# A change to a kernel

A Trainium2 kernel in raw Bass. Each change is traced through the code before it is run; then its result is given, and at the end why.

## The inputs

The reference program's inputs, by name, type and shape:

~~~text
L0_attn_a_x: float32 [4, 1024, 256]
L0_attn_a_norm_w: float32 [256]
L0_attn_a_in_proj_w: float32 [1024, 256]
L0_attn_a_conv_w: float32 [512, 1, 4]
L0_attn_a_conv_b: float32 [512]
L0_attn_a_x_proj_w: float32 [48, 512]
L0_attn_a_dt_proj_w: float32 [512, 16]
L0_attn_a_dt_proj_b: float32 [512]
L0_attn_a_A_log: float32 [512, 16]
L0_attn_a_D_param: float32 [512]
L0_attn_a_out_proj_w: float32 [256, 512]
L0_attn_b_wq: float32 [256, 256]
L0_attn_b_wk: float32 [256, 256]
L0_attn_b_wv: float32 [256, 256]
L0_attn_b_wo: float32 [256, 256]
L0_attn_b_Aq: float32 [256, 8]
L0_attn_b_Bq: float32 [8, 256]
L0_attn_b_Av: float32 [256, 8]
L0_attn_b_Bv: float32 [8, 256]
L0_ffn_fast_b: float32 [16, 16]
L0_ffn_w_fc: float32 [1024, 256]
L0_ffn_w_proj: float32 [256, 1024]
L0_ffn_u: float32 [1024, 16]
L0_ffn_v: float32 [16, 256]
L0_ffn_gate: float32 []
L1_attn_a_W_qkv: float32 [768, 256]
L1_attn_a_b_qkv: float32 [768]
L1_attn_b_ln1_w: float32 [256]
L1_attn_b_ln1_b: float32 [256]
L1_attn_b_q_w: float32 [256, 256]
L1_attn_b_q_b: float32 [256]
L1_attn_b_k_w: float32 [256, 256]
L1_attn_b_k_b: float32 [256]
L1_attn_b_v_w: float32 [256, 256]
L1_attn_b_v_b: float32 [256]
L1_attn_b_o_w: float32 [256, 256]
L1_attn_b_o_b: float32 [256]
L1_attn_b_ln2_w: float32 [256]
L1_attn_b_ln2_b: float32 [256]
L1_attn_b_fc_w: float32 [1024, 256]
L1_attn_b_fc_b: float32 [1024]
L1_attn_b_proj_w: float32 [256, 1024]
L1_attn_b_proj_b: float32 [256]
L1_ffn_gate_w: float32 [256, 8]
L1_ffn_gate_bias: float32 [8]
L1_ffn_w_gate: float32 [8, 256, 128]
L1_ffn_w_up: float32 [8, 256, 128]
L1_ffn_w_down: float32 [8, 128, 256]
L1_ffn_sw_gate: float32 [256, 256]
L1_ffn_sw_up: float32 [256, 256]
L1_ffn_sw_down: float32 [256, 256]
~~~

## The kernel

This version passes the check below. Parts that the changes do not touch are left out, as marked.

~~~python
from contextlib import ExitStack
import numpy as np
import concourse.bass as bass
from concourse import mybir
from concourse.alu_op_type import AluOpType as ALU
F32 = mybir.dt.float32
BF16 = mybir.dt.bfloat16
ACT = mybir.ActivationFunctionType
AX = mybir.AxisListType
P = 128
B, L, D = 4, 1024, 256
T = B * L
TILES = T // P
GT = 4
G = TILES // GT
GN = GT * P
KD = D // P
EPS = 1e-5
HID = 1024
HB = HID // P
class Ctx:
# ... lines 22 to 24 left out
        self.ident = self.keep("ident", [P, P])
        self.prepared = {}
        self.x_loaded = [nc.alloc_semaphore(f"x_loaded{i}") for i in range(3)]
    def keep(self, name, shape, dt=F32):
        return self.stack.enter_context(self.nc.sbuf_tensor(name, shape, dt))
# ... lines 30 to 33 left out
class Local:
# ... lines 35 to 45 left out
    def sb(self, name, shape, dt=F32):
        return self.stack.enter_context(self.nc.sbuf_tensor(f"{self.stage}_{name}", shape, dt))
    def ps(self, name, shape, dt=F32):
        return self.stack.enter_context(self.nc.psum_tensor(f"{self.stage}_{name}", shape, dt))
    def sem(self, name):
        self.sems.append(self.nc.alloc_semaphore(f"{self.stage}_{name}"))
        return self.sems[-1]
class Norm:
# ... lines 54 to 56 left out
        self.mv = s.sb("moments", [P, GT, 2])
        self.ve = s.sb("var_eps", [P, GT])
        self.rstd = s.sb("rstd", [P, GT])
        self.half = s.sb("minus_half", [P, GT])
# ... lines 61 to 73 left out
    def moments(self, dve, g):
        for j in range(GT):
            dve.bn_stats(self.st[:, j, :], self.c.x_tile(self.tile(g, j))).then_inc(self.stats_ready, 1)
        dve.wait_ge(self.stats_ready, g * GT + GT)
        dve.sem_inc(self.stats_seen, 1)
        for j in range(GT):
            dve.bn_aggr(self.mv[:, j, :], self.st[:, j, :]).then_inc(self.moments_ready, 1)
    def pool_prologue(self, pool):
        pool.memset(self.half[:, :], -0.5).then_inc(self.half_ready, 1)
        pool.memset(self.eps[:, :], EPS).then_inc(self.half_ready, 1)
        pool.wait_ge(self.half_ready, 2)
    def power(self, pool, g):
# ... lines 86 to 88 left out
        pool.tensor_tensor(self.rstd[:, :], self.ve[:, :], self.half[:, :], ALU.pow).then_inc(self.rstd_ready, 1)
    def normalise(self, dve, g, first=False):
        dve.wait_ge(self.rstd_ready, g + 1)
        if not first:
            dve.wait_ge(self.xn_used, g)
        for j in range(GT):
            dve.tensor_scalar(self.xn[:, j, :], self.c.x_tile(self.tile(g, j)), self.mv[:, j, 0:1],
                              self.rstd[:, j:j + 1], ALU.subtract, ALU.mult).then_inc(self.xn_ready, 1)
    def transposes(self, pe, g, first=False):
        pe.wait_ge(self.xn_ready, g * GT + GT)
        if not first:
            pe.wait_ge(self.xT_ready, g * KD)
        for k in range(KD):
            for j in range(GT):
                mm = pe.transpose(self.trp[:, k, j * P:(j + 1) * P], self.xn[:, j, k * P:(k + 1) * P],
                                  self.c.ident[:, :])
        mm.then_inc(self.xn_used, 1)
    def copy_out(self, act, g, gemms_done=None, count=None):
        act.wait_ge(self.xn_used, g + 1)
        if gemms_done is not None:
            act.wait_ge(gemms_done, count)
        for k in range(KD):
            act.copy(self.xT[:, k, :], self.trp[:, k, :]).then_inc(self.xT_ready, 1)
class TwiceNorm(Norm):
# ... lines 113 to 121 left out
    def power(self, pool, g):
# ... lines 123 to 130 left out
        pool.tensor_tensor(self.r2[:, :], self.v2e[:, :], self.half[:, :], ALU.pow).then_inc(self.r2_ready, 1)
    def normalise(self, dve, g, z_of, first=False):
        dve.wait_ge(self.rstd_ready, g + 1)
        for j in range(GT):
            dve.tensor_scalar(z_of(j), self.c.x_tile(self.tile(g, j)), self.mv[:, j, 0:1],
                              self.rstd[:, j:j + 1], ALU.subtract, ALU.mult).then_inc(self.z_ready, 1)
        dve.wait_ge(self.r2_ready, g + 1)
        if not first:
            dve.wait_ge(self.xn_used, g)
        for j in range(GT):
            dve.wait_ge(self.z_ready, g * GT + j + 1)
            dve.tensor_scalar(self.xn[:, j, :], z_of(j), self.r2[:, j:j + 1], None, ALU.mult).then_inc(self.xn_ready, 1)
# ... lines 143 to 152 left out
def stage_mamba(c):
    nc = c.nc
    bc = nc.dram_tensor("mamba_bc", (2 * NS, T), F32, kind="Internal").ap()
    with Local(c, "mamba") as s:
        banks = s.ps("banks", [P, 8, 512])
        norm = TwiceNorm(c, s, trp=banks[:, 6:8, :])
# ... lines 159 to 184 left out
        S = {n: s.sem(n) for n in names.split()}
        START = {"z_added": 2, "relu_ready": 1, "bc_stored": 16, "h_ready": AHEAD, "hc_ready": AHEAD, "hc_used": CB,
                 "skip_ready": CB, "yg_ready": CB, "out_used": 4, "out_filled": 2, "delta_ready": CB}
        def sem(n):
            return S[n]
# ... lines 190 to 195 left out
        with nc.Block() as block:
            @block.sync
            def _(sp):
# ... lines 199 to 207 left out
                def store(g):
                    sp.wait_ge(sem("xd_ready"), g + 1)
                    sp.dma_start(bc[:, bass.ds(g * GN, GN)], xd[DTR:XD, :]).then_inc(sem("bc_stored"), 16)
                def loads(g, after):
                    sp.wait_ge(sem("bc_stored"), g * 16 + 16 + START["bc_stored"])
                    for st in range(NS):
# ... lines 214 to 216 left out
                        sp.dma_start(bcs[:, st % 4, :, :], src.to_broadcast((P, 2, GN))).then_inc(sem(f"bc_loaded{st % 4}"), 16)
# ... lines 218 to 222 left out
            def _(pe):
                def front(g, n):
                    if n == 5:
                        pe.wait_ge(sem("relu_ready"), g * CB + 1)
# ... lines 227 to 266 left out
                def group(g, v, before, after):
                    for n in range(N):
                        sums(g, n)
                        if before and n in OUT_AT:
                            output(g - 1, 1 - v, OUT_AT.index(n))
                        if after:
                            front(g + 1, n)
                            front_end(g + 1, 1 - v, n)
# ... lines 275 to 286 left out
            def _(pool):
                norm.pool_prologue(pool)
                def inputs(g, v, n):
# ... lines 290 to 296 left out
                    pool.wait_ge(sem("h_ready"), g * N + n + 1 + AHEAD - CB)
                    pool.tensor_tensor(dBu[:, k, :], du[:, v, k, :], bcs[:, st % 4, 0, :], ALU.mult).then_inc(sem("dBu_ready"), 1)
                def group(g, v, before, after):
                    for n in range(N):
                        inputs(g, v, n)
                        if after and n == 4:
                            norm.power(pool, g + 1)
                        if after and n in (14, 18):
                            add_z(g + 1, (n - 14) // 4)
# ... lines 306 to 315 left out
            def _(act):
                def front(g, v, n, first=False):
                    if n == 9:
                        norm.copy_out(act, g, *(() if first else (sem("hp_filled"), g * 8)))
                    if n in COPY_AT:
# ... lines 321 to 323 left out
                        act.copy(xi[:, i, PAD:PAD + GN], banks[:, FB[i], :]).then_inc(sem("hp_used"), 1)
# ... lines 325 to 333 left out
                    if n == 44:
                        act.wait_ge(sem("xp_filled"), g + 1)
                        act.wait_ge(sem("bc_stored"), g * 16 + 16)
                        act.copy(xd[0:XD, :], banks[0:XD, 6, :]).then_inc(sem("xd_ready"), 1)
                    if 50 <= n < 54:
# ... lines 339 to 345 left out
                        act.activation(delta[:, v, k, :], banks[:, FB[(k + 1) % 4], :], ACT.Relu, bias=chan[:, k, 5:6])\
                           .then_inc(sem("relu_ready"), 1)
                    if n == 54:
                        for k in range(CB):
                            act.wait_ge(sem("abs_ready"), g * CB + k + 1)
                            act.activation(ex[:, k, :], ex[:, k, :], ACT.Exp, scale=-1.0).then_inc(sem("exp_ready"), 1)
# ... lines 352 to 355 left out
                def decay(g, v, n):
# ... lines 357 to 359 left out
                    act.wait_ge(sem("h_ready"), g * N + n + 1)
                    act.activation(dA[:, n % AHEAD, :], delta[:, v, k, :], ACT.Exp, scale=a_neg[:, k, st:st + 1])\
                       .then_inc(sem("dA_ready"), 1)
                def group(g, v, before, after):
                    for n in range(N):
                        decay(g, v, n)
                        if after:
                            front(g + 1, 1 - v, n)
# ... lines 368 to 372 left out
                group_loop(act, group)
            @block.vector
            def _(dve):
                STEPS = TAPS - 1
                def front(g, v, n, first=False):
                    if n == 0:
                        norm.moments(dve, g)
                    if n == 2:
# ... lines 381 to 384 left out
                        else:
                            dve.tensor_copy(xi[:, :, 0:PAD], xi[:, :, GN:GN + PAD]).then_inc(sem("carry_ready"), 1)
                    if n == 3:
                        dve.wait_ge(sem("z_added"), g * 2 + 2)
                        norm.normalise(dve, g, lambda j: zt[:, j, :], first=first)
                    for k, j in ((k, n - CONV_AT[k]) for k in range(CB) if CONV_AT[k] <= n < CONV_AT[k] + TAPS):
                        src = xi[:, k, j:j + GN]
# ... lines 392 to 397 left out
                        else:
                            dve.wait_ge(sem("conv_step"), (g * CB + k) * STEPS + j)
                            ins = dve.scalar_tensor_tensor(u[:, v, k, :], src, chan[:, k, j:j + 1], u[:, v, k, :],
# ... lines 401 to 406 left out
                def scan(g, v, n):
# ... lines 408 to 415 left out
                    dve.tensor_tensor_scan(h[:, n % AHEAD, :], dA[:, n % AHEAD, :], dBu[:, k, :],
                                           0.0 if v == 0 else h_end[:, st, k:k + 1], ALU.mult, ALU.add).then_inc(sem("h_ready"), 1)
                def times_c(g, n):
                    st, k = n // CB, n % CB
                    dve.wait_ge(sem("h_ready"), g * N + n + 1 + START["h_ready"])
                    dve.wait_ge(sem("hc_used"), g * N + n + 1)
                    dve.tensor_tensor(hc[:, k, :], h[:, n % AHEAD, :], bcs[:, st % 4, 1, :], ALU.mult).then_inc(sem("hc_ready"), 1)
                def keep_end(g, st):
                    dve.wait_ge(sem("h_ready"), g * N + st * CB + CB + START["h_ready"])
                    at = (st % 2) * CB
                    dve.tensor_copy(h_end[:, st, :], h[:, at:at + CB, GN - 1]).then_inc(sem("h_end_ready"), 1)
# ... lines 427 to 434 left out
                def add(g, i):
                    dve.wait_ge(sem("out_filled"), g * 2 + i + 1 + START["out_filled"])
                    at = c.x_pair(g * 2 + i)
                    dve.tensor_tensor(at, banks[:, 4 + i, :], at, ALU.add).then_inc(sem("out_used"), 1)
                def group(g, v, before, after):
# ... lines 440 to 456 left out
                for n in ("z_added", "relu_ready", "h_ready", "hc_ready", "hc_used", "skip_ready", "yg_ready", "out_used",
# ... lines 458 to 461 left out
                dve.wait_ge(sem("loaded"), 16 * 7)
                for k in range(KD):
                    dve.tensor_scalar(win[:, k, :], win[:, k, :], nw[:, k:k + 1], None, ALU.mult).then_inc(sem("w_ready"), 1)
                dve.wait_ge(sem("a_ready"), 1)
                dve.tensor_scalar(a_neg[:, :, :], a_log[:, :, :], -1.0, None, ALU.mult).then_inc(sem("a_ready"), 1)
                dve.wait_ge(c.x_loaded[0], 16)
                for n in range(N):
                    front(0, 0, n, first=True)
                dve.wait_ge(c.x_loaded[1], 16 * B)
                group_loop(dve, group)
                skip(G - 1, 1)
                for k in range(CB):
                    gate(G - 1, 1, k)
                for i in range(2):
                    add(G - 1, i)
RANK = 16
# ... lines 478 to 485 stand in the diff
        scale = s.sb("scale", [P, HB + KD])
        half = s.sb("half", [P, HB + KD])
        nhalf = s.sb("nhalf", [P, HB + KD])
        hi = s.sb("hi", [P, (HB + KD), HID])
        uT = s.sb("uT", [RANK, HID])
        fb = s.sb("fb", [RANK, RANK])
# ... lines 492 to 502 stand in the diff
            @block.sync
            def _(sp):
                sp.dma_start(wfc[:, :, :], c.ins["w_fc"].rearrange("(b p) d -> p b d", p=P)).then_inc(loaded, 16)
                sp.dma_start(wpr[:, :, :], c.ins["w_proj"].rearrange("(b p) d -> p b d", p=P)).then_inc(loaded, 16)
                sp.dma_start(uT[:, :], c.ins["uT"]).then_inc(small_loaded, 16)
                sp.dma_start(fb[:, :], c.ins["fast_b"]).then_inc(small_loaded, 16)
                sp.dma_start(v[:, :], c.ins["v"]).then_inc(small_loaded, 16)
                sp.dma_start(gate[:, :], c.ins["gate"].to_broadcast((RANK, 1))).then_inc(small_loaded, 16)
# ... lines 511 to 517 stand in the diff
                    done += last - first
                    dve.wait_ge(step, done)
                    at = slice(first, last)
                    dve.tensor_scalar(scale[:, at], scale[:, at], 1.0 / n, EPS, ALU.mult, ALU.max).then_inc(step, 1)
                    dve.wait_ge(step, done + 1)
                    dve.tensor_scalar(half[:, at], scale[:, at], 0.5, None, ALU.mult).then_inc(step, 1)
                    dve.tensor_scalar(nhalf[:, at], scale[:, at], -0.5, None, ALU.mult).then_inc(step, 1)
                    done += 3
# ... lines 526 to 544 stand in the diff
                for n in range(2):
                    mm = pe.matmul(pu[:, n, :], fb[:, :], uT[:, n * 512:(n + 1) * 512], start=True, stop=True)
                mm.then_inc(uf_ready, 1)
                pe.wait_ge(uf_scaled, 1)
                pe.wait_ge(tern_ready, HB)
                for k in range(KD):
                    for n in range(2):
                        for b in range(4):
                            pe.matmul(pw[:, 2 * k + n, b * P:(b + 1) * P], wfc[:, 4 * n + b, k * P:(k + 1) * P],
                                      c.ident[:, :], start=(b == 0), stop=False, skip_group_check=True)
                        mm = pe.matmul(pw[:, 2 * k + n, :], v[:, k * P:(k + 1) * P], ufT[:, n * 512:(n + 1) * 512],
                                       start=False, stop=True, skip_group_check=True)
                        mm.then_inc(tr_ready, 1)
                pe.wait_ge(tern_ready, HB + KD)
                for b in range(0, HB, 2):
                    pe.wait_ge(tr_used, b // 2 + 1)
                    for i in range(2):
                        for k in range(KD):
# ... lines 563 to 568 stand in the diff
                    act.wait_ge(tr_ready, i + 1)
                    act.copy(w1T[:, i // 2, (i % 2) * 512:(i % 2 + 1) * 512], pw[:, i, :]).then_inc(tr_used, 1)
# ... lines 571 to 619 stand in the diff
                norm.power(pool, 0)
                with pool.Fori(1, G) as g:
# ... lines 622 to 664 stand in the diff
KS = PARTS * AD
KM = KS + 2
Q_TILES = L // P
CHUNKS = 12
HG = 4
VP = 32
ST = 3
LORA_SCALE = 4.0
LORA_R = 8
def stage_attn(c):
    nc = c.nc
    with Local(c, "attn") as s:
        banks = s.ps("banks", [P, 8, 512])
        norm = Norm(c, s, trp=banks[:, 0:2, :])
        w = s.sb("w", [P, KD, 3 * D])
        wo = s.sb("wo", [P, KD, D])
# ... lines 681 to 702 left out
        oT = (s.sb("oT", [P, KD, GN]), rb[:, :, :, :].rearrange("p a h d -> p (a h d)").rearrange("p (k n) -> p k n", k=KD))
        names = ("loaded lora_filled w_ready qkv_filled qp_used roped r_ready p1_ready r1_ready p2_ready p3_ready dup_ready "
                 "stT_filled evac_act evac_dve sa_filled sa_used max_ready part_ready m_ready mt_filled mt_copied "
                 "m_loaded st_filled exp_ready pv_done vh_ready ov_ready ot_filled rec_ready o_used oT_filled oT_ready y_ready y_used consts zeroed parts_seen")
        S = {n: s.sem(n) for n in names.split()}
        def sem(n):
            return S[n]
        START = {"qp_used": 2, "p3_ready": 2, "r_ready": 2, "r1_ready": 2, "evac_act": 1, "evac_dve": 1, "sa_used": 2,
                 "exp_ready": ST + 2 * CHUNKS, "pv_done": ST + HG * CHUNKS, "vh_ready": 1, "ov_ready": 2, "ot_filled": 2,
                 "mt_copied": 1, "m_loaded": 16, "o_used": 1, "oT_ready": 1, "y_used": 1}
# ... lines 713 to 716 left out
        STEPS = [(kt, half, max(kt * P, half * 512), (half + 1) * 512 - max(kt * P, half * 512))
                 for kt in range(Q_TILES) for half in range(kt // GT, 2)]
        A_CHUNKS = [(qt, half, at, size) for qt in reversed(range(Q_TILES)) for half, (at, size) in enumerate(chunks(qt))]
        def head_loop(engine, body):
            body(0, 0, 0)
            with engine.Fori(0, HG - 1) as hh:
                for j in range(1, HG):
                    body(hh * HG + j, hh, j)
                body(hh * HG + HG, hh + 1, 0)
            for h in range(AH - HG + 1, AH):
                body(h, h // HG, h % HG)
        with nc.Block() as block:
            @block.sync
            def _(sp):
# ... lines 731 to 739 left out
                with sp.Fori(0, B) as b:
                    with sp.Fori(0, AH) as h:
# ... lines 742 to 744 left out
            def _(pe):
                def project(b, t):
                    at, j = 2 + 2 * (t % 2), t % GT
                    pe.wait_ge(sem("qp_used"), b * Q_TILES + t + 1)
                    for n, size, bank in ((0, 512, at), (512, 256, at + 1)):
                        for k in range(KD):
                            mm = pe.matmul(banks[:, bank, 0:size], norm.xT[:, k, j * P:(j + 1) * P], w[:, k, n:n + size],
# ... lines 752 to 767 left out
                def scores_q(b, h, i):
                    qt, half, at, size = A_CHUNKS[i]
                    pe.wait_ge(sem("sa_used"), (b * AH + h) * CHUNKS + i + 1)
                    diag = at + size == (qt + 1) * P
                    mm = pe.matmul(banks[:, i % 2, 0:size], qT[0:KS, bass.ds(h, 1), qt * P:(qt + 1) * P],
                                   kT[0:KS, bass.ds(h, 1), at:at + size], start=True, stop=not diag, skip_group_check=True)
                    if diag:
                        mm = pe.matmul(banks[:, i % 2, size - P:size], causal[:, 2, :], causal[:, 0, :],
                                       start=False, stop=True, skip_group_check=True)
                    mm.then_inc(sem("sa_filled"), 1)
                def scores_k(b, h, i):
                    H = b * AH + h
                    kt, _, at, size = STEPS[i]
# ... lines 781 to 783 left out
                    diag = at == kt * P
                    mm = pe.matmul(banks[:, 2 + i % ST, 0:size], kT[:, bass.ds(h, 1), kt * P:(kt + 1) * P],
                                   qT[:, bass.ds(h, 1), at:at + size], start=True, stop=not diag, skip_group_check=True)
                    if diag:
# ... lines 788 to 790 left out
                def values(b, h, hg, j, i, before=0):
                    kt, half, at, size = STEPS[i]
# ... lines 793 to 796 left out
                    if kt == 0 and j == 0:
                        pe.wait_ge(sem("ov_ready"), b * (2 * AH // HG) + hg * 2 + half + 1)
                    pe.matmul(banks[j * VP:(j + 1) * VP, 6 + half, at - half * 512:at - half * 512 + size], vh[:, j, kt, :],
                              probs[:, i % ST, 0:size], start=(kt == 0), stop=(at == kt * P and (kt + 1) % GT == 0),
# ... lines 801 to 807 left out
                def turn(b, hg, u, copied):
# ... lines 809 to 812 left out
                    for n in range(GT):
                        mm = pe.transpose(banks[:, 5, n * P:(n + 1) * P], ov[:, (u * GT + n) * P:(u * GT + n + 1) * P],
                                          c.ident[:, :])
                    mm.then_inc(sem("ot_filled"), 1)
                def body(b, h, hg, j):
# ... lines 818 to 842 left out
                with pe.Fori(0, B) as b:
# ... lines 844 to 846 left out
                    pe.wait_ge(sem("y_used"), b * 2 + 1)
# ... lines 848 to 882 left out
                    for u in range(2):
# ... lines 884 to 888 left out
                        mm.then_inc(sem("y_ready"), 1)
# ... lines 890 to 926 left out
            def _(act):
                def evac(b, t, i):
# ... lines 929 to 931 left out
                    act.copy(dst, bf[6 + i % 2][0:rows, :, :]).then_inc(sem("evac_act"), 1)
                def first_part(b, t):
# ... lines 934 to 937 left out
                    act.copy(stk[:, t % 4, :, 0:AD], r[:, t % 2]).then_inc(sem("p1_ready"), 1)
                def second_part(b, t):
                    act.wait_ge(sem("r1_ready"), b * Q_TILES + t + 3)
                    act.copy(stk[:, t % 4, :, 4 * AD:5 * AD], r1[:, t % 2]).then_inc(sem("p2_ready"), 1)
                def exps(b, h, i):
                    H = b * AH + h
                    size = STEPS[i][3]
# ... lines 945 to 948 left out
                def copy_max(b, h):
# ... lines 950 to 952 left out
                    act.copy(nmT[:, :], bf[5][0:2 * Q_TILES, 0, :]).then_inc(sem("mt_copied"), 1)
                def copy_sums(b, hg, u):
# ... lines 955 to 957 left out
                    act.copy(ov[:, u * 512:(u + 1) * 512], banks[:, 6 + u, :]).then_inc(sem("ov_ready"), 1)
                def body(b, h, hg, j):
                    peeled = isinstance(h, int)
                    for i in range(CHUNKS):
                        exps(b, h, i)
                        if i == 1 and j == 0 and not (peeled and h == 0):
                            copy_sums(b, hg - 1, 1)
                        if i == 4 and not (peeled and h == AH - 1):
                            copy_max(b, h + 1)
                        if i == 9 and j == HG - 1:
                            copy_sums(b, hg, 0)
# ... lines 969 to 971 left out
                act.copy(causal[:, :, :], causal32[:, :, :]).then_inc(sem("consts"), 1)
                with act.Fori(0, B) as b:
                    for t in range(LAST):
                        if t < Q_TILES:
                            if t == 0:
                                norm.copy_out(act, b * 2)
                            if t == GT - 1:
                                norm.copy_out(act, b * 2 + 1, sem("qkv_filled"), b * Q_TILES + GT)
# ... lines 980 to 991 left out
                    for u in range(2):
                        act.wait_ge(sem("oT_filled"), b * 2 + u + 1)
                        for k in range(KD):
                            act.copy(oT[u][:, k, :], banks[:, 6 * u + k, :]).then_inc(sem("oT_ready"), 1)
            @block.vector
            def _(dve):
                def rotate(b, t):
# ... lines 999 to 1007 left out
                    for e in range(2):
                        last = dve.tensor_tensor(rb2[:, :, :, e], qk2[:, :, :, 1 - e],
                                                 sn[:, :, e].unsqueeze(1).to_broadcast((P, 2 * AH, AD // 2)), ALU.mult)
                    last.then_inc(sem("roped"), 1)
# ... lines 1012 to 1015 left out
                def remainder(b, t):
                    dve.wait_ge(sem("p1_ready"), b * Q_TILES + t + 1)
                    dve.wait_ge(sem("p3_ready"), b * Q_TILES + t + 1)
                    dve.tensor_tensor(r1[:, t % 2], r[:, t % 2], stk[:, t % 4, :, 0:AD], ALU.subtract).then_inc(sem("r1_ready"), 1)
# ... lines 1020 to 1031 left out
                def chunk_max(b, h, slot, i):
                    qt, half, _, size = A_CHUNKS[i]
# ... lines 1034 to 1036 left out
                def head_max(b, h, slot):
# ... lines 1038 to 1043 left out
                    dve.tensor_tensor(nmb[:, slot, 1, :], nm[:, slot, :], nmb[:, slot, 0, :], ALU.subtract).then_inc(sem("m_ready"), 1)
                def normalise(b, hg, u):
                    R = b * (2 * AH // HG) + hg * 2 + u
                    dve.wait_ge(sem("ot_filled"), R + 1 + START["ot_filled"])
                    oo = banks[:, 5, :].rearrange("p (q j d) -> p q j d", j=HG, d=VP)
                    dve.reciprocal(rec[:, u, :, :], oo[:, :, :, AD]).then_inc(sem("rec_ready"), 1)
                    dve.wait_ge(sem("rec_ready"), R + 1)
                    for n in range(GT):
                        last = dve.tensor_tensor(o[:, u * GT + n, bass.ds(hg * (HG * AD), HG * AD)].rearrange("p (j d) -> p j d", d=AD),
                                                 oo[:, n, :, 0:AD],
                                                 rec[:, u, n, :].unsqueeze(2).to_broadcast((P, HG, AD)), ALU.mult)
                    last.then_inc(sem("o_used"), 1)
                def body(b, h, hg, j):
                    peeled = isinstance(h, int)
                    for i in range(CHUNKS):
                        if not (peeled and h >= AH - 2):
                            chunk_max(b, h + 2, j % 2, i)
                        if j == 0 and not (peeled and h == 0) and i in (6, 10):
                            normalise(b, hg - 1, (i - 6) // 4)
                    if not (peeled and h >= AH - 2):
                        head_max(b, h + 2, j % 2)
# ... lines 1065 to 1077 left out
                def sequence(b, last=False):
# ... lines 1079 to 1098 left out
                    for u in range(2):
                        dve.wait_ge(sem("y_ready"), b * 2 + u + 1)
                        at = c.x[:, bass.ds((b * 2 + u) * GT * D, GT * D)]
                        dve.tensor_tensor(at, banks[:, 2 + 2 * u:4 + 2 * u, :].rearrange("p a n -> p (a n)"), at, ALU.add)\
                           .then_inc(sem("y_used"), 1)
# ... lines 1104 to 1108 left out
NH, HDIM = 16, 16
SEQ = B
LIN_SCALE = HDIM ** -0.5 * SEQ ** -0.5
def stage_lin(c):
    nc = c.nc
    with Local(c, "lin") as s:
        norm = Norm(c, s, tile=lambda g, j: j * G + g)
# ... lines 1116 to 1122 left out
        yp = s.ps("yp", [P, SEQ, D])
        loaded, qkv_filled, qkv_copied, biased = s.sem("loaded"), s.sem("qkv_filled"), s.sem("qkv_copied"), s.sem("biased")
        suffix_ready, qk_ready, score_ready = s.sem("suffix_ready"), s.sem("qk_ready"), s.sem("score_ready")
        pv_ready, y_ready, y_used = s.sem("pv_ready"), s.sem("y_ready"), s.sem("y_used")
# ... lines 1127 to 1136 left out
        with nc.Block() as block:
# ... lines 1138 to 1143 left out
            def _(pe):
# ... lines 1145 to 1153 left out
                def sums(g, first=False):
                    for q in range(SEQ):
                        pe.wait_ge(pv_ready, g * SEQ + q + 1 + PV)
                        if q % 2 == 0 and not first:
                            pe.wait_ge(y_used, g * 2 - 1 + q // 2)
# ... lines 1159 to 1161 left out
                        if q % 2 == 1:
                            mm.then_inc(y_ready, 1)
# ... lines 1164 to 1166 left out
                def group(g, slot, before, after, after2):
                    if after:
                        norm.transposes(pe, g + 1)
                        project(g + 1)
                    sums(g, first=not before)
                walk(pe, group)
            @block.gpsimd
            def _(pool):
# ... lines 1175 to 1186 left out
                def group(g, slot, before, after, after2):
                    if after2:
                        norm.power(pool, g + 2)
                    if after:
                        bias_and_suffix(g + 1, 1 - slot)
# ... lines 1192 to 1197 left out
            def _(act):
                def group(g, slot, before, after, after2):
                    if before:
                        norm.copy_out(act, g, qkv_filled, g * SEQ)
                    else:
                        norm.copy_out(act, g)
                    act.wait_ge(pv_ready, g * SEQ + SEQ)
                    for j in range(SEQ):
                        act.wait_ge(qkv_filled, g * SEQ + j + 1)
                        act.copy(qkv[:, slot, j, :, :].rearrange("p a n -> p (a n)"), qp[:, j % 2, 0:3 * D]).then_inc(qkv_copied, 1)
# ... lines 1208 to 1210 left out
            def _(dve):
# ... lines 1212 to 1224 left out
                def products(g, slot, first=False):
                    dve.wait_ge(score_ready, g * SEQ + SEQ)
                    if not first:
                        dve.wait_ge(y_ready, g * 2)
                    for q in range(SEQ):
                        for t in range(SEQ):
                            last = dve.tensor_tensor(pv[:, q, t * D:(t + 1) * D].rearrange("p (h d) -> p h d", d=HDIM),
# ... lines 1232 to 1234 left out
                        last.then_inc(pv_ready, 1)
                def add(g):
                    for i in range(2):
                        dve.wait_ge(y_ready, g * 2 + i + 1)
                        at = x4[:, 2 * i:2 * i + 2, bass.ds(g * D, D)]
                        dve.scalar_tensor_tensor(at, yp[:, 2 * i:2 * i + 2, :], LIN_SCALE, at, ALU.mult,
                                                 ALU.add).then_inc(y_used, 1)
                def group(g, slot, before, after, after2):
                    if after2:
                        norm.moments(dve, g + 2)
                    scores(g, slot, first=not before)
                    if after2:
                        norm.normalise(dve, g + 2)
                    products(g, slot, first=not before)
                    if before:
                        add(g - 1)
# ... lines 1251 to 1258 left out
EG = 4
SB_ = 2
MB = E + SB_
ROUTED_SCALE = 2.5
# ... lines 1263 to 1279 left out
def stage_moe(c, name, out=None):
    nc = c.nc
    wg, wu, wd, wr, bias, below, w_loaded = (c.prepared["moe"][n] for n in ("wg", "wu", "wd", "wr", "bias", "below", "loaded"))
    with Local(c, name) as s:
        norm = Norm(c, s)
# ... lines 1285 to 1287 left out
        pair = s.sb("pair", [P, GT, EG])
# ... lines 1289 to 1297 left out
        hp = s.ps("hp", [P, 4, GN])
        yp = s.ps("yp", [P, GT, D])
# ... lines 1300 to 1303 left out
        h_ready, y_ready, y_used = s.sem("h_ready"), s.sem("y_ready"), s.sem("y_used")
        STEPS = 18
        stored = s.sem("stored")
        with nc.Block() as block:
            if out is not None:
                @block.sync
                def _(sp):
                    def store(g, b, v):
                        sp.wait_ge(y_used, g * 2 + 2)
# ... lines 1313 to 1326 left out
            def _(pe):
                def transposes(g, first=False):
                    if not first:
                        pe.wait_ge(h_ready, g * MB - SB_)
                    norm.transposes(pe, g, first)
# ... lines 1332 to 1340 left out
                def broadcast(g, e):
                    if e == 0:
                        pe.wait_ge(w_ready, g + 1)
                    if e >= 2:
                        pe.wait_ge(h_ready, g * MB + e - 1)
# ... lines 1346 to 1362 left out
                def down(g, first=False):
                    pe.wait_ge(h_ready, g * MB + MB)
                    for j in range(GT):
                        if j % 2 == 0 and not first:
                            pe.wait_ge(y_used, g * 2 - 1 + j // 2)
                        for b in range(MB):
                            mm = pe.matmul(yp[:, j, :], h[:, b, j * P:(j + 1) * P], wd[:, b, :],
                                           start=(b == 0), stop=(b == MB - 1))
                        if j % 2 == 1:
                            mm.then_inc(y_ready, 1)
# ... lines 1373 to 1387 left out
            def _(act):
                def group(g, first=False):
# ... lines 1390 to 1407 left out
            def _(dve):
                def ranks(g, n, values, at):
# ... lines 1410 to 1417 left out
                    for j in range(GT):
                        last = dve.tensor_tensor(b_[:, j], b_[:, j], tri[:, j], ALU.mult)
# ... lines 1420 to 1425 left out
                def gate(g):
                    def step(ins, n):
# ... lines 1428 to 1444 left out
                    for j in range(GT):
                        last = dve.tensor_scalar(w[:, j, :], tmp[:, j, :], wsum[:, j:j + 1], ROUTED_SCALE, ALU.mult, ALU.mult)
                    last.then_inc(w_ready, 1)
                def blocks(g, first=False, last=False):
                    for b in range(MB):
# ... lines 1450 to 1454 left out
                        up = hp[:, 2 * (b % 2) + 1, :]
# ... lines 1456 to 1466 left out
                def add(g):
                    for i in range(2):
                        dve.wait_ge(y_ready, g * 2 + i + 1)
                        at = c.x_pair(g * 2 + i)
                        dve.tensor_tensor(at, yp[:, 2 * i:2 * i + 2, :].rearrange("p a n -> p (a n)"), at,
                                          ALU.add).then_inc(y_used, 1)
# ... lines 1473 to 1487 left out
MH, MD = 16, 16
# ... lines 1489 to 1496 left out
        norm = TwiceNorm(c, s)
# ... lines 1498 to 1615 left out
def mix_heads(c, scr, scr_o, stored_o, qz, cleared, fw):
    nc = c.nc
    with Local(c, "mixB") as s:
# ... lines 1619 to 1642 left out
        with nc.Block() as block:
            @block.sync
            def _(sp):
# ... lines 1646 to 1656 left out
                def diagonal(block_):
                    step = P + MD
# ... lines 1659 to 1677 left out
            def _(pe):
# ... lines 1679 to 1685 left out
                def half(n, slot, first=False):
# ... lines 1687 to 1725 left out
            def _(act):
                def half(n, slot, first=False):
# ... lines 1728 to 1742 left out
            def _(dve):
                def normalise(n, slot, i, early):
                    dve.wait_ge(pv_done, n * QH + (i + 1) * (QH // 2))
                    if i == 0 and not early:
                        dve.wait_ge(stored_o, (n - 1) * 16)
                    o = op[:, i, 0:OB * (MD + 1)].rearrange("p (a d) -> p a d", d=MD + 1)
                    dve.reciprocal(rec[:, slot, i * OB:(i + 1) * OB], o[:, :, MD]).then_inc(rec_ready, 1)
                    dve.wait_ge(rec_ready, n * 2 + i + 1)
                    dve.tensor_tensor(oh[:, slot, i * OB:(i + 1) * OB, :], o[:, :, 0:MD],
                                      rec[:, slot, i * OB:(i + 1) * OB].unsqueeze(2).to_broadcast((P, OB, MD)),
                                      ALU.mult).then_inc(o_ready, 1)
                def half(n, slot, first=False, early=False):
# ... lines 1755 to 1765 left out
                for slot in range(2):
                    last = dve.memset(ve[:, slot, :, MD:MD + 1], 1.0)
# ... lines 1768 to 1773 left out
def mix_finish(c, z, scr_o, fw):
    nc = c.nc
    with Local(c, "mixC") as s:
        norm = Norm(c, s)
# ... lines 1778 to 1783 left out
        hp = s.ps("hp", [P, 4, GN])
        yp = s.ps("yp", [P, GT, D])
# ... lines 1786 to 1788 left out
        h_filled, h_ready, y_ready, y_used = s.sem("h_filled"), s.sem("h_ready"), s.sem("y_ready"), s.sem("y_used")
# ... lines 1790 to 1792 left out
        with nc.Block() as block:
# ... lines 1794 to 1809 left out
            def _(pe):
# ... lines 1811 to 1830 left out
                def group(g, first=False, last=False):
# ... lines 1832 to 1873 left out
            def _(act):
# ... lines 1875 to 1880 left out
                def group(g, first=False, last=False):
                    if first:
                        norm.copy_out(act, g)
                    else:
                        norm.copy_out(act, g, h_filled, g * HB)
                    for b in range(HB):
                        if b == 2 and not last:
                            turned(g + 1)
                        act.wait_ge(h_filled, g * HB + b + 1)
                        if b == 0 and not first:
                            act.wait_ge(y_ready, g * 2)
                        act.activation(h[:, b, :], hp[:, b % 4, :], ACT.Gelu, bias=fcb[:, b:b + 1]).then_inc(h_ready, 1)
# ... lines 1893 to 1925 left out
                def add(g):
                    dve.wait_ge(za_step, g * ZA + 4)
                    xg = c.x[:, bass.ds(g * GT * D, GT * D)]
                    xg3 = xg.rearrange("p (j d) -> p j d", d=D)
                    dve.tensor_tensor(xg3, xg3, pb[:, :].unsqueeze(1).to_broadcast((P, GT, D)), ALU.add).then_inc(xb_ready, 1)
                    dve.wait_ge(xb_ready, g + 1)
                    for i in range(2):
                        dve.wait_ge(y_ready, g * 2 + i + 1)
                        at = c.x_pair(g * 2 + i)
                        dve.tensor_tensor(at, flat(yp[:, 2 * i:2 * i + 2, :]), at, ALU.add).then_inc(y_used, 1)
# ... lines 1936 to 2041 left out
def kernel(**inputs):
# ... lines 2043 to 2046 left out
    for name, a in {**host_layouts(inputs), **host_constants()}.items():
        a = np.ascontiguousarray(a)
        arrays[f"in_{name}_dram"] = a
        ins[name] = nc.dram_tensor(f"in_{name}_dram", a.shape, mybir.dt.from_np(a.dtype), kind="ExternalInput").ap()
# ... lines 2051 to 2054 left out
~~~

## The check

Each version is built for the chip and then run in the instruction-level simulator with its race detector on. The run must end, and the outputs must be finite and agree with the reference within bounds. A version can fail by a data race, a semaphore race, a deadlock, NaN or inf, wrong values, a read of memory that it has not written, or a refusal by the build. The simulator fills memory that was never written with NaN and refuses most reads of bytes that still belong to an earlier tile. The race detector takes semaphore waits and drains, with what follows from them, as order. Queue order serves between TensorE's matmuls and transposes, except in the row-tile case below; on another engine it does not order a compute instruction's write after an earlier compute instruction's read, whatever the distance. It also counts as data races, when nothing orders them, two engines on one PSUM bank and 32-partition quadrant, reads included; two matmuls from different row tiles of one tiling mode into one bank and quadrant; and two Pool instructions in which different Q7 cores both read or both write the same 16 partitions, the cores being counted from each operand's start partition. A wait on an engine's compute instruction covers its earlier compute instructions. Most reads of SBUF or PSUM bytes last written under another tensor's name are refused, padding included.

## Change 1, to the kernel above

~~~diff
--- before.py
+++ after.py
@@ -478,8 +478,9 @@
 def prepare_ffn(c):
     nc = c.nc
     w1T = c.keep("ffn_w1T", [P, KD, HID])
-    w2T = c.keep("ffn_w2T", [P, HB, D])
-    c.prepared["ffn"] = (w1T, w2T)
+    w2T = c.keep("ffn_w2T", [P, HB, D], BF16)
+    w2s = c.keep("ffn_w2s", [P, 2, D])
+    c.prepared["ffn"] = (w1T, w2T, w2s)
     with Local(c, "ffnprep") as s:
         wfc = s.sb("wfc", [P, HB, D])
         wpr = s.sb("wpr", [P, KD, HID])
@@ -492,11 +493,15 @@
         v = s.sb("v", [RANK, D])
         gate = s.sb("gate", [RANK, 1])
         ufT = s.sb("ufT", [RANK, HID])
+        ones = s.sb("ones", [P, P])
+        diag = s.sb("diag", [P, KD, P])
+        psc = s.ps("psc", [P, D])
         pu = s.ps("pu", [RANK, 2, 512])
         pw = s.ps("pw", [P, 4, 512])
         loaded, small_loaded = s.sem("loaded"), s.sem("small_loaded")
         step, uf_ready, uf_scaled = s.sem("step"), s.sem("uf_ready"), s.sem("uf_scaled")
         tern_ready, tr_ready, tr_used = s.sem("tern_ready"), s.sem("tr_ready"), s.sem("tr_used")
+        diag_ready, scale_filled = s.sem("diag_ready"), s.sem("scale_filled")
         rows = [(wfc[:, b, :], hi[:, b, 0:D], D) for b in range(HB)] + \
                [(wpr[:, b, :], hi[:, HB + b, :], HID) for b in range(KD)]
         with nc.Block() as block:
@@ -511,7 +516,7 @@
             @block.vector
             def _(dve):
                 done = 0
-                def matrix(first, last, n):
+                def matrix(first, last, n, scaled):
                     nonlocal done
                     for i in range(first, last):
                         dve.tensor_reduce(scale[:, i:i + 1], rows[i][0], AX.X, ALU.add, apply_absolute_value=True).then_inc(step, 1)
@@ -526,19 +531,24 @@
                     dve.wait_ge(step, done)
                     for i in range(first, last):
                         w, up, _ = rows[i]
-                        dve.tensor_scalar(up, w, half[:, i:i + 1], scale[:, i:i + 1], ALU.is_gt, ALU.mult).then_inc(step, 1)
+                        size, times = (scale[:, i:i + 1], (ALU.mult,)) if scaled else (None, ())
+                        dve.tensor_scalar(up, w, half[:, i:i + 1], size, ALU.is_gt, *times).then_inc(step, 1)
                         dve.wait_ge(step, done + 1)
-                        dve.tensor_scalar(w, w, nhalf[:, i:i + 1], scale[:, i:i + 1], ALU.is_lt, ALU.mult).then_inc(step, 1)
+                        dve.tensor_scalar(w, w, nhalf[:, i:i + 1], size, ALU.is_lt, *times).then_inc(step, 1)
                         dve.wait_ge(step, done + 2)
                         done += 2
                         dve.tensor_tensor(w, up, w, ALU.subtract).then_inc(tern_ready, 1)
+                dve.memset(ones[:, :], 1.0).then_inc(diag_ready, 1)
                 dve.wait_ge(loaded, 32)
-                matrix(0, HB, D)
+                matrix(0, HB, D, True)
                 dve.wait_ge(uf_ready, 1)
                 dve.wait_ge(small_loaded, 64)
                 dve.tensor_scalar(ufT[:, :], pu[:, :, :].rearrange("p a n -> p (a n)"), gate[:, 0:1], None,
                                   ALU.mult).then_inc(uf_scaled, 1)
-                matrix(HB, HB + KD, HID)
+                matrix(HB, HB + KD, HID, False)
+                for k in range(KD):
+                    dve.tensor_scalar(diag[:, k, :], c.ident[:, :], scale[:, HB + k:HB + k + 1], None, ALU.mult)\
+                       .then_inc(diag_ready, 1)
             @block.tensor
             def _(pe):
                 pe.wait_ge(small_loaded, 64)
@@ -563,6 +573,10 @@
                             mm = pe.transpose(pw[:, b // 2, i * D + k * P:i * D + (k + 1) * P],
                                               wpr[:, k, (b + i) * P:(b + i + 1) * P], c.ident[:, :])
                     mm.then_inc(tr_ready, 1)
+                pe.wait_ge(diag_ready, 1 + KD)
+                for k in range(KD):
+                    mm = pe.matmul(psc[:, k * P:(k + 1) * P], ones[:, :], diag[:, k, :], start=True, stop=True)
+                mm.then_inc(scale_filled, 1)
             @block.scalar
             def _(act):
                 for i in range(4):
@@ -571,49 +585,74 @@
                 for i in range(4):
                     act.wait_ge(tr_ready, 5 + i)
                     act.copy(w2T[:, 2 * i:2 * i + 2, :].rearrange("p a n -> p (a n)"), pw[:, i, :]).then_inc(tr_used, 1)
+                act.wait_ge(scale_filled, 1)
+                for i in range(2):
+                    act.copy(w2s[:, i, :], psc[:, :]).then_inc(tr_used, 1)
+SP_ = 3
+HR = 4
 def stage_ffn(c, name):
     nc = c.nc
-    w1T, w2T = c.prepared["ffn"]
+    w1T, w2T, w2s = c.prepared["ffn"]
     with Local(c, name) as s:
         norm = Norm(c, s)
-        r = s.sb("relu", [P, 2, GN])
-        h = s.sb("h", [P, HB, GN])
+        r = s.sb("relu", [P, HR, GN])
+        h = s.sb("h", [P, HR, GN])
+        rest = s.sb("rest", [P, HR, GN])
+        hs = s.sb("hs", [P, 2, HB, SP_, GN], BF16)
+        ys = s.sb("ys", [P, 2, 2 * D])
         hp = s.ps("hp", [P, 4, GN])
         yp = s.ps("yp", [P, GT, D])
-        h_filled, relu_ready, h_ready = s.sem("h_filled"), s.sem("relu_ready"), s.sem("h_ready")
-        y_ready, y_used = s.sem("y_ready"), s.sem("y_used")
+        h_filled, relu_ready, h_ready, hi_ready = s.sem("h_filled"), s.sem("relu_ready"), s.sem("h_ready"), s.sem("hi_ready")
+        rest_ready, mid_ready, lo_ready = s.sem("rest_ready"), s.sem("mid_ready"), s.sem("lo_ready")
+        y_ready, ys_ready, y_used = s.sem("y_ready"), s.sem("ys_ready"), s.sem("y_used")
+        def pairs(engine, body):
+            body(0, 0)
+            with engine.Fori(0, G // 2 - 1) as m:
+                body(m * 2 + 1, 1)
+                body(m * 2 + 2, 0)
+            body(G - 1, 1)
         with nc.Block() as block:
             @block.tensor
             def _(pe):
-                def up(g, first=False):
+                def up(g):
                     pe.wait_ge(norm.xT_ready, g * KD + KD)
                     for b in range(HB):
-                        if not (first and b < 4):
+                        if not (isinstance(g, int) and g == 0 and b < 4):
                             pe.wait_ge(h_ready, g * HB + b - 3)
                         for k in range(KD):
                             mm = pe.matmul(hp[:, b % 4, :], w1T[:, k, b * P:(b + 1) * P], norm.xT[:, k, :],
                                            start=(k == 0), stop=(k == KD - 1))
                         mm.then_inc(h_filled, 1)
-                def down(g, first=False):
-                    pe.wait_ge(h_ready, g * HB + HB)
+                def down(g, v):
+                    pe.wait_ge(lo_ready, g * HB + HB)
                     for j in range(GT):
-                        if j % 2 == 0 and not first:
-                            pe.wait_ge(y_used, g * 2 - 1 + j // 2)
+                        if j % 2 == 0 and not (isinstance(g, int) and g == 0):
+                            pe.wait_ge(ys_ready, g * 2 - 1 + j // 2)
                         for b in range(HB):
-                            mm = pe.matmul(yp[:, j, :], h[:, b, j * P:(j + 1) * P], w2T[:, b, :],
-                                           start=(b == 0), stop=(b == HB - 1))
+                            for a in range(SP_):
+                                mm = pe.matmul(yp[:, j, :], hs[:, v, b, a, j * P:(j + 1) * P], w2T[:, b, :],
+                                               start=(b == 0 and a == 0), stop=(b == HB - 1 and a == SP_ - 1))
                         if j % 2 == 1:
                             mm.then_inc(y_ready, 1)
                 norm.transposes(pe, 0, first=True)
-                up(0, first=True)
+                up(0)
                 norm.transposes(pe, 1)
-                down(0, first=True)
                 up(1)
-                with pe.Fori(2, G) as g:
-                    norm.transposes(pe, g)
-                    down(g - 1)
-                    up(g)
-                down(G - 1)
+                norm.transposes(pe, 2)
+                down(0, 0)
+                up(2)
+                with pe.Fori(1, G // 2 - 1) as m:
+                    norm.transposes(pe, m * 2 + 1)
+                    down(m * 2 - 1, 1)
+                    up(m * 2 + 1)
+                    norm.transposes(pe, m * 2 + 2)
+                    down(m * 2, 0)
+                    up(m * 2 + 2)
+                norm.transposes(pe, G - 1)
+                down(G - 3, 1)
+                up(G - 1)
+                down(G - 2, 0)
+                down(G - 1, 1)
             @block.gpsimd
             def _(pool):
                 norm.pool_prologue(pool)
@@ -622,43 +661,84 @@
                     norm.power(pool, g)
             @block.scalar
             def _(act):
-                def relu(g, first=False):
-                    for b in range(HB):
-                        act.wait_ge(h_filled, g * HB + b + 1)
-                        if not (first and b < 2):
-                            act.wait_ge(h_ready, g * HB + b - 1)
-                        act.activation(r[:, b % 2, :], hp[:, b % 4, :], ACT.Relu).then_inc(relu_ready, 1)
+                def split(g, v):
+                    for b in range(HB + 2):
+                        if b < HB:
+                            act.wait_ge(h_filled, g * HB + b + 1)
+                            if not (isinstance(g, int) and g == 0 and b < HR):
+                                act.wait_ge(h_ready, g * HB + b - HR + 1)
+                            act.activation(r[:, b % HR, :], hp[:, b % 4, :], ACT.Relu).then_inc(relu_ready, 1)
+                        if 1 <= b < HB + 1:
+                            act.wait_ge(h_ready, g * HB + b)
+                            if b == 1 and not (isinstance(g, int) and g < 2):
+                                act.wait_ge(y_ready, g * 2 - 2)
+                            act.copy(hs[:, v, b - 1, 0, :], h[:, (b - 1) % HR, :]).then_inc(hi_ready, 1)
+                        if b == HB and not (isinstance(g, int) and g == G - 1):
+                            norm.copy_out(act, g + 1, h_filled, g * HB + HB)
+                        if b >= 2:
+                            act.wait_ge(rest_ready, g * HB + b - 1)
+                            act.copy(hs[:, v, b - 2, 1, :], rest[:, (b - 2) % HR, :]).then_inc(mid_ready, 1)
                 norm.copy_out(act, 0)
-                relu(0, first=True)
-                with act.Fori(1, G) as g:
-                    norm.copy_out(act, g, h_filled, g * HB)
-                    relu(g)
+                def group(g, v):
+                    split(g, v)
+                pairs(act, group)
             @block.vector
             def _(dve):
-                def square(g, first=False):
-                    for b in range(HB):
-                        dve.wait_ge(relu_ready, g * HB + b + 1)
-                        if b == 0 and not first:
-                            dve.wait_ge(y_ready, g * 2)
-                        dve.tensor_tensor(h[:, b, :], r[:, b % 2, :], r[:, b % 2, :], ALU.mult).then_inc(h_ready, 1)
+                def split(g, v):
+                    for b in range(HB + 2):
+                        if b < HB:
+                            dve.wait_ge(relu_ready, g * HB + b + 1)
+                            if not (isinstance(g, int) and g == 0 and b < HR):
+                                dve.wait_ge(hi_ready, g * HB + b - HR + 1)
+                                dve.wait_ge(rest_ready, g * HB + b - HR + 1)
+                            dve.tensor_tensor(h[:, b % HR, :], hp[:, b % 4, :], r[:, b % HR, :], ALU.mult).then_inc(h_ready, 1)
+                        if 1 <= b < HB + 1:
+                            dve.wait_ge(hi_ready, g * HB + b)
+                            if not (isinstance(g, int) and g == 0 and b <= HR):
+                                dve.wait_ge(lo_ready, g * HB + b - HR)
+                            dve.tensor_tensor(rest[:, (b - 1) % HR, :], h[:, (b - 1) % HR, :], hs[:, v, b - 1, 0, :],
+                                              ALU.subtract).then_inc(rest_ready, 1)
+                        if b >= 2:
+                            dve.wait_ge(mid_ready, g * HB + b - 1)
+                            if b == 2 and not (isinstance(g, int) and g < 2):
+                                dve.wait_ge(y_ready, g * 2 - 2)
+                            dve.tensor_tensor(hs[:, v, b - 2, 2, :], rest[:, (b - 2) % HR, :], hs[:, v, b - 2, 1, :],
+                                              ALU.subtract).then_inc(lo_ready, 1)
                 def add(g):
                     for i in range(2):
                         dve.wait_ge(y_ready, g * 2 + i + 1)
+                        if not (isinstance(g, int) and g == 0):
+                            dve.wait_ge(y_used, g * 2 + i - 1)
+                        dve.tensor_tensor(ys[:, i, :], yp[:, 2 * i:2 * i + 2, :].rearrange("p a n -> p (a n)"),
+                                          w2s[:, :, :].rearrange("p a n -> p (a n)"), ALU.mult).then_inc(ys_ready, 1)
+                    for i in range(2):
+                        dve.wait_ge(ys_ready, g * 2 + i + 1)
                         pair = c.x_pair(g * 2 + i)
-                        dve.tensor_tensor(pair, yp[:, 2 * i:2 * i + 2, :].rearrange("p a n -> p (a n)"), pair,
-                                          ALU.add).then_inc(y_used, 1)
+                        dve.tensor_tensor(pair, ys[:, i, :], pair, ALU.add).then_inc(y_used, 1)
                 norm.moments(dve, 0)
                 norm.normalise(dve, 0, first=True)
                 norm.moments(dve, 1)
                 norm.normalise(dve, 1)
-                square(0, first=True)
-                with dve.Fori(1, G - 1) as g:
-                    norm.moments(dve, g + 1)
-                    add(g - 1)
-                    norm.normalise(dve, g + 1)
-                    square(g)
+                split(0, 0)
+                norm.moments(dve, 2)
+                norm.normalise(dve, 2)
+                split(1, 1)
+                add(0)
+                with dve.Fori(1, G // 2 - 1) as m:
+                    norm.moments(dve, m * 2 + 1)
+                    norm.normalise(dve, m * 2 + 1)
+                    split(m * 2, 0)
+                    add(m * 2 - 1)
+                    norm.moments(dve, m * 2 + 2)
+                    norm.normalise(dve, m * 2 + 2)
+                    split(m * 2 + 1, 1)
+                    add(m * 2)
+                norm.moments(dve, G - 1)
+                norm.normalise(dve, G - 1)
+                split(G - 2, 0)
+                add(G - 3)
+                split(G - 1, 1)
                 add(G - 2)
-                square(G - 1)
                 add(G - 1)
 AH, AD = 16, 16
 PARTS = 6
~~~

### Trace

1. The diff, hunk by hunk.
   - `prepare_ffn`: `w2T` becomes BF16 and `w2s` [P,2,D] F32 is kept.
   - ffnprep gains SBUF `ones` and `diag`, PSUM `psc` [P,256], and semaphores `diag_ready` and `scale_filled`.
   - `matrix` takes `scaled`; w_proj stays unscaled, and DVE then writes `diag`.
   - PE adds two matmuls into `psc`; ACT adds two copies into `w2s`.
   - `stage_ffn` buffers: 4-slot rings `r`, `h`, `rest`; `hs` [P,2,8,3,512] BF16; `ys` [P,2,512].
   - PE `up`/`down` have new waits and a new schedule.
   - ACT and DVE get `split`; `add` goes through `ys`.

2. Numbers: G = 8, GN = 512, HB = 8, KD = 2. The new per-partition sizes are `hs` 49152, `r`, `h` and `rest` 8192 each, and `ys` 4096 bytes. `h` and `r` took 20480 before. Growth is about 57 KB; kept growth is -4096 + 2048. The kept data includes x at 32 KiB and w1T at 8 KiB. The total cannot be formed exactly, but nothing printed brings it near 208 KiB.

3. Does the ternary form keep the values? For w_proj `times` is empty and `size` is None, so `up` = (w > half), w = (w < -half), and the result is in {-1,0,1}, exact in BF16. The scale belongs to w_proj row d, the output column of `yp`, so it can be applied after the sum. `diag[:, k, :]` is ident times `scale[:, HB+k]`; ones.T @ diag puts scale[n] in column k*128+n on every partition. The order matches "(b p) d". `w2s` holds that row twice, matching the two j of a `yp` pair.

4. Order in ffnprep. `scale` is written before `dve.wait_ge(step, done + 1)`, so `diag` reads finished data. `diag_ready` gets 1 from the memset and 2 from the loop, all on DVE; the PE wait for 3 needs all of them. `c.ident` is now read by DVE: its writer is in left-out lines, and no printed load in this block brings it, while PE reads it here without a wait of its own. `tr_used` now reaches 10; PE waits on it only up to 4. ACT copies follow `scale_filled`.

5. PSUM in ffnprep: `psc` 1 KiB, `pu` 2 banks, `pw` 4 banks, within 8. The second `psc` matmul's start clears bits, not data, and the first group is complete. Could `pu` start 1 KiB into a bank and cross? That depends on how the raw allocator rounds, which no printed line decides. The Trainium skill does not say; a small risk remains. `psc` shares no time with the `pu` read, since PE waits for `diag_ready` after it.

6. PE operands: `hs` and `w2T` are both BF16, moving width is 256, and output is fp32. Per j there are 24 matmuls with start only at b=0,a=0 and stop at b=7,a=2. j=0 closes before j=1 starts in the same bank, so cleared bits harm nothing.

7. `hp` ring. Now DVE reads `hp[:, b % 4, :]` too. It waits `relu_ready` n+1 (n = g*8+b), after ACT's read, so the two engines are not in one bank together. PE rewrites after `h_ready` n-3, which is block n-4's product. hp * relu(hp) equals relu squared, with one PSUM input.

8. Rings. `r`: ACT waits `h_ready` n-3, so the last reader n-4 is done. `h`: DVE waits `hi_ready` and `rest_ready` n-3, covering both readers. `rest` for index b-1: DVE waits `lo_ready` g*8+b-4, index b-5 done, and that followed ACT's mid copy. In g=0 the skip `b <= HR` covers indices 0 to 3, all first uses; b=5 waits for 1.

9. Reads after writes: the hi copy waits `h_ready` g*8+b; rest waits `hi_ready` g*8+b; mid waits `rest_ready` g*8+b-1; lo waits `mid_ready` g*8+b-1. Each is exactly the count of the index read. Rest's own `h` is covered through ACT's wait.

10. `hs` half v: group g overwrites g-2. ACT waits `y_ready` 2g-2 at b=1, before its first `hs` write, and DVE at b=2, before its first; down(g-2) ends at 2(g-2)+2 = 2g-2. DVE's old reads came before `lo_ready`, on which that down waited. Symbolic g=1 waits for 0. Are parts complete for `down(g)`? `lo_ready` g*8+8 implies mid and hi.

11. `ys`/`yp`: slot i waits `y_used` 2g+i-1, which is (g-1)*2+i+1, the previous reader. The product is read after `ys_ready` 2g+i+1. PE `down(g)` waits `ys_ready` 2g-1 at j=0 and 2g at j=2, one bank each.

12. Group sequences. `pairs`: 0; m=0..2 gives 1,2 / 3,4 / 5,6; 7. PE: T0 up0 T1 up1 T2 down0 up2; m=1: T3 down1 up3 T4 down2 up4; m=2: T5 down3 up5 T6 down4 up6; T7 down5 up7 down6 down7. DVE: split0, norm2, split1, add0; m=1: norm3 split2 add1 norm4 split3 add2; m=2: norm5 split4 add3 norm6 split5 add4; norm7 split6 add5 split7 add6 add7. All eight groups appear once, with v = g mod 2.

13. Deadlock, inside a split? ACT iteration b needs DVE h b-1 and rest b-2; DVE's rest b-2 needs ACT's copy b-2, one iteration older. The chain steps backwards. ACT at b=8 does hi 7 and then `copy_out(g+1)`, needing T(g+1). T1 is after up0, which needs only `h_ready` 4; `h_filled` 8 is up0's end. DVE's rest 7 is not blocked. Mids 6 and 7 come after the copy.

14. Middle: split2 on ACT, copy_out(3) needs T3, which needs norm3, before split2 on DVE. down1 needs `lo_ready` 16 from split1 and `ys_ready` 1 and 2 from add0; both precede. add1 waits `y_ready` 4; down1 comes before up3, not needing split3. Last: T7 needs norm7, placed before split6; split7 waits `y_ready` 12 from down5, before up7; down6 needs `ys_ready` 12 from add5, before split7. No cycle.

15. Norm: moments(g+1) still follows normalise(g), and `stats_ready` covers the earlier `mv` readers. `copy_out(g+1)` rewrites xT after `h_filled` g*8+8. T(g) waits `xT_ready` 2g, set in split(g-2).

16. Precision: h - hi and rest - mid are fp32 subtractions, so three BF16 parts keep about 24 bits; products with ±1 are exact. Mixed fp32/BF16 inputs are converted on read by VectorE, as the Trainium skill's VectorE pages describe stream conversion.

17. Weighing: no printed line yields a race, a cycle or a wrong count. The riskiest new access is the overwrite of `hs[:, v, ...]`, closed by `act.wait_ge(y_ready, g * 2 - 2)` and its DVE twin. What remains is `psc` placement and unseen space. The forecast is a pass.

Verdict before the run: it passes the check (chance of passing: 82 in 100).

### Result

The version passed the check. It also gave the right result on a Trainium2 chip.

## Why change 1 passed

A near version deadlocked:

~~~text
DeadlockException: Deadlock detected!
simulate(): machine quiescent with 47 timeline(s) still parked — deadlock:
  core 0 I-6831: parked on SemWait { wait: SyncWait { sync_type: semaphore, id: 114, ant_name: Some("ffn1_h_ready"), wait_mode: sem_ge_imm, wait_value: Some(1), wait_reg: None }, receive_overhead_ns: 29 }
  core 0 I-7433: parked on SemWait { wait: SyncWait { sync_type: semaphore, id: 105, ant_name: Some("ffn1_moments_ready"), wait_mode: sem_ge_reg, wait_value: None, wait_reg: Some("Pool_tmp_7430") }, receive_overhead_ns: 35 }
[cut]
~~~

From that version to this one:

~~~diff
--- before.py
+++ after.py
@@ -639,12 +639,18 @@
                 norm.transposes(pe, 1)
                 up(1)
+                norm.transposes(pe, 2)
                 down(0, 0)
-                with pe.Fori(1, G // 2) as m:
-                    norm.transposes(pe, m * 2)
-                    up(m * 2)
+                up(2)
+                with pe.Fori(1, G // 2 - 1) as m:
+                    norm.transposes(pe, m * 2 + 1)
                     down(m * 2 - 1, 1)
-                    norm.transposes(pe, m * 2 + 1)
                     up(m * 2 + 1)
+                    norm.transposes(pe, m * 2 + 2)
                     down(m * 2, 0)
+                    up(m * 2 + 2)
+                norm.transposes(pe, G - 1)
+                down(G - 3, 1)
+                up(G - 1)
+                down(G - 2, 0)
                 down(G - 1, 1)
             @block.gpsimd
@@ -668,4 +674,6 @@
                                 act.wait_ge(y_ready, g * 2 - 2)
                             act.copy(hs[:, v, b - 1, 0, :], h[:, (b - 1) % HR, :]).then_inc(hi_ready, 1)
+                        if b == HB and not (isinstance(g, int) and g == G - 1):
+                            norm.copy_out(act, g + 1, h_filled, g * HB + HB)
                         if b >= 2:
                             act.wait_ge(rest_ready, g * HB + b - 1)
@@ -673,6 +681,4 @@
                 norm.copy_out(act, 0)
                 def group(g, v):
-                    if not (isinstance(g, int) and g == G - 1):
-                        norm.copy_out(act, g + 1, h_filled, g * HB + HB)
                     split(g, v)
                 pairs(act, group)
~~~

The change splits h into BF16 parts, and ACT also carries `norm.copy_out` for the next group. The place most easily broken is ACT's copy_out(g+1).

It waits for `xn_used` g+2 from `transposes(g+1)`, which PE issues after `up(g)`. `up(g)` needs ACT itself: at g = 0, b = 4, PE waits for `h_ready` 1, and that product follows ACT's first Relu. The passing version puts the copy under `if b == HB and not (...)`. By then ACT has issued all eight Relus and the last hi copy, so `up(g)` can finish.

The near version ran copy_out(1, `h_filled`, 8) before `split(0, 0)`. ACT stood at `xn_used` 2, PE at `ffn1_h_ready` >= 1, and DVE, which had likely reached `split(0, 0)`, at `relu_ready` 1. The first printed line is likely PE's wait at b = 4. Pool's wait on `ffn1_moments_ready` is likely downstream.

Traced, not run: PE's old order with only the copy moved shows no cycle, since `down(g)` needs split(g) and add(g-1), both before the work that waits on it.

The rule comes from the code: an in-order queue must not wait for work whose producer needs a later instruction of that queue. The message shows the stop.

The trace in hindsight. The forecast was right. Step 13 decided it: it places copy_out at b = 8, notes that T1 follows up0, and that up0 needs at most `h_ready` 4, all produced by then. Step 14 carries this through a middle group and the last. Steps 2, 4 and 5 leaned on left-out allocations, the unseen writer of `c.ident` and the placement of `psc`. The result settles these: the space fits, the identity is ready, and `psc` is placed legally, on the chip as well.

To carry over. When a copy for the next group is moved in an engine's queue, list what its wait needs on the other engines and check that none of that needs an instruction placed later in the same queue, starting with the first ring-reuse wait (here b = 4).
